# A change to a kernel

A Trainium2 kernel in raw Bass. Each change is traced through the code before it is run; then its result is given, and at the end why.

## The inputs

From the reference program:

~~~python
kernel_name = 'mk_perceiver_d1_seqx_r4_843d24'
~~~

The reference program's inputs, by name, type and shape:

~~~text
x: float32 [32, 64, 256]
ctx_768: float32 [32, 1601, 192]
L0_xattn_Wq: float32 [256, 1024]
L0_xattn_Wkv: float32 [192, 2048]
L0_xattn_Wproj: float32 [1024, 256]
L0_xattn_bproj: float32 [256]
L0_attn_W_in: float32 [1024, 256]
L0_attn_conv_w: float32 [512, 4]
L0_attn_conv_b: float32 [512]
L0_attn_W_xproj: float32 [33, 512]
L0_attn_A_log: float32 [16]
L0_attn_D_param: float32 [512]
L0_attn_W_out: float32 [256, 512]
L0_ffn_gW1: float32 [256, 256]
L0_ffn_gb1: float32 [256]
L0_ffn_gW2: float32 [8, 256]
L0_ffn_gb2: float32 [8]
L0_ffn_eW1: float32 [8, 1024, 256]
L0_ffn_eb1: float32 [8, 1024]
L0_ffn_eW2: float32 [8, 256, 1024]
L0_ffn_eb2: float32 [8, 256]
~~~

## The kernel

This version passes the check below. Parts that the changes do not touch are left out, as marked.

~~~python
from contextlib import ExitStack
import numpy as np
import concourse.bass as bass
from concourse import mybir
F32 = mybir.dt.float32
F16 = mybir.dt.float16
ALU = mybir.AluOpType
ACT = mybir.ActivationFunctionType
AX_X = mybir.AxisListType.X
P = 128
B, T, C = 32, 64, 256
J, CTX = 1601, 192
H, DK = 16, 64
HP = H // 2
PAIR_TOK = 2 * T
NPAIR = B // 2
# ... lines 17 to 20 left out
SCALE = DK ** -0.5
EPS = 1e-5
DI, DS, DC = 512, 16, 4
# ... lines 24 to 30 left out
class LayerNorm:
    def __init__(self, nc, ctx, tag, X, ident, psum, xT, nhalf, xn=None):
        def sb(name, shape):
            return ctx.enter_context(nc.sbuf_tensor(f"{tag}_{name}", shape, F32))
        def sem(name):
            return ctx.enter_context(nc.semaphore(f"{tag}_{name}"))
        self.X, self.ident, self.psum, self.xT, self.nhalf = X, ident, psum, xT, nhalf
        self.stats = sb("stats", [P, NPAIR, 6])
        self.diff = sb("diff", [P, NPAIR])
        self.var = sb("var", [P, NPAIR])
        self.mean = sb("mean", [P, NPAIR])
        self.rstd = sb("rstd", [P, NPAIR])
        self.xn = xn if xn is not None else sb("xn", [P, NPAIR, C])
        self.stats_done = sem("stats_done")
        self.var_done = sem("var_done")
        self.rstd_done = sem("rstd_done")
# ... lines 47 to 49 left out
        self.kept = sem("kept")
    def statistics(self, dve):
        st = self.stats
        with dve.Fori(0, NPAIR // 8) as i:
            for u in range(8):
                n = i * 8 + u
                dve.bn_stats(st[:, bass.ds(n, 1), :].rearrange("p a s -> p (a s)"),
                             self.X[:, bass.ds(n, 1), :].rearrange("p a c -> p (a c)")).then_inc(self.stats_done, 1)
        dve.wait_ge(self.stats_done, NPAIR)
        dve.tensor_tensor(self.diff[:, :], st[:, :, 1], st[:, :, 4], ALU.subtract).then_inc(self.stats_done, 1)
        dve.tensor_tensor(self.mean[:, :], st[:, :, 1], st[:, :, 4], ALU.add).then_inc(self.stats_done, 1)
        dve.tensor_tensor(self.var[:, :], st[:, :, 2], st[:, :, 5], ALU.add).then_inc(self.stats_done, 1)
        dve.wait_ge(self.stats_done, NPAIR + 1)
        dve.scalar_tensor_tensor(self.rstd[:, :], self.diff[:, :], 0.25, self.diff[:, :], ALU.mult,
                                 ALU.mult).then_inc(self.stats_done, 1)
        dve.wait_ge(self.stats_done, NPAIR + 4)
        dve.tensor_scalar(self.mean[:, :], self.mean[:, :], 0.5, None, ALU.mult).then_inc(self.stats_done, 1)
        dve.scalar_tensor_tensor(self.diff[:, :], self.var[:, :], 1.0 / C, self.rstd[:, :], ALU.mult,
                                 ALU.add).then_inc(self.stats_done, 1)
        dve.wait_ge(self.stats_done, NPAIR + 6)
        dve.tensor_scalar(self.var[:, :], self.diff[:, :], EPS, None, ALU.add).then_inc(self.var_done, 1)
    def vector(self, dve):
        self.statistics(dve)
        dve.wait_ge(self.rstd_done, 1)
        for n in range(NPAIR):
            dve.tensor_scalar(self.xn[:, n, :], self.X[:, n, :], self.mean[:, n:n + 1], self.rstd[:, n:n + 1],
                              ALU.subtract, ALU.mult).then_inc(self.normed, 1)
    def gpsimd(self, pool):
        pool.wait_ge(self.var_done, 1)
        pool.tensor_tensor(self.rstd[:, :], self.var[:, :], self.nhalf[:, :], ALU.pow).then_inc(self.rstd_done, 1)
    def turn(self, pe, g):
        pe.wait_ge(self.normed, 2 * g + 2)
        if g >= 4:
            pe.wait_ge(self.kept, g - 3)
# ... lines 84 to 88 left out
    def keep(self, act, g):
        act.wait_ge(self.turned, g + 1)
        act.activation(self.xT[:, :, 2 * g * P:(2 * g + 2) * P].rearrange("p k (n t) -> p k n t", n=2),
                       bank(self.psum, 4 + g % 4).rearrange("p (n k t) -> p k n t", n=2, k=2),
                       ACT.Copy).then_inc(self.kept, 1)
    def tensor(self, pe):
        for g in range(NPAIR // 2):
            self.turn(pe, g)
    def scalar(self, act):
        for g in range(NPAIR // 2):
# ... lines 99 to 101 left out
        half = Q0[:, :, :, :].rearrange("p s b n -> p (s b n)")
# ... lines 103 to 127 left out
def build(nc, a, out):
    with ExitStack() as top:
        def sem(name):
            return top.enter_context(nc.semaphore(name))
        def tensor_in(ctx):
            def sb(name, shape, dt=F32):
                return ctx.enter_context(nc.sbuf_tensor(name, shape, dt))
            return sb
        sb = tensor_in(top)
        psum = top.enter_context(nc.psum_tensor("psum", [P, 8 * 512], F32))
        X = sb("X", [P, NPAIR, C])
        ident = sb("ident", [P, P])
        nhalf = sb("nhalf", [P, NPAIR])
        xT = sb("xT", [P, 2, B * T + 2 * PAIR_TOK])
        XS = nc.dram_tensor("x_rows", (B * T, C), F32, kind="Internal").ap()
        with ExitStack() as mid:
            Q0 = tensor_in(mid)("Q0", [P, 4, 2, H * T], F16)
            ss = StateSpaceWeights(Q0, sem)
            attention(nc, a, sem, tensor_in, psum, X, ident, nhalf, xT, Q0, ss)
            state_space(nc, a, sem, tensor_in, psum, X, ident, nhalf, xT, XS, ss)
        experts(nc, a, out, sem, tensor_in, psum, X, ident, nhalf, xT)
# ... lines 149 to 155 stand in the diff
        qT = sb("qT", [P, HP, 2, PAIR_TOK], F16)
        Q = [Q0, sb("Q1", [P, 4, 2, H * T], F16)]
        yN = [sb(f"yN{i}", [P, JN, 2 * CTX], F16) for i in range(2)]
        yT = [sb(f"yT{i}", [P, 3, J + 1], F16) for i in range(2)]
        JH = 801
        PIECES, RING = 8, 3
        stage = [sb(f"stage{i}", [P, JH]) for i in range(RING)]
        prob = sb("prob", [P, J])
        ph = sb("ph", [P, JN * P], F16)
        pl = sb("pl", [P, JN * P], F16)
        hT = [sb(f"hT{i}", [P, JN, P], F16) for i in range(2)]
        lT = [sb(f"lT{i}", [P, JN, P], F16) for i in range(2)]
        Olo = sb("Olo", [P, CTX])
        Oh = [sb(f"Oh{i}", [P, 3 * P], F16) for i in range(2)]
        OT = sb("OT", [P, HP, 2, 3, P], F16)
        R = [sb(f"R{i}", [P, 2, 4, PAIR_TOK], F16) for i in range(2)]
        mx = sb("mx", [P, 4])
        nb = sb("nb", [P, 2])
        den = sb("den", [P, 4])
        rden = sb("rden", [P, 4])
        bpr = sb("bpr", [P, C])
# ... lines 177 to 188 stand in the diff
        psS = psum[:, 0:2048]
        psP = bank(psum, 4, C)
        psT = bank(psum, 5)
        psO = bank(psum, 6)
        psM = bank(psum, 7)
        wk_flat = WkD[:, :, :, :, :].rearrange("p w g h n -> p w (g h n)")
        CUTS = HP // 2
        def fold_bank(n):
            return bank(psum, 4 + n % 3).rearrange("p (g c) -> p g c", c=C)
# ... lines 198 to 231 left out
        NT = 16 * NPAIR
        BEHIND = 2
        def place(G):
            p, t = divmod(G, 16)
            b, tt = divmod(t, HP)
# ... lines 237 to 241 left out
        def half_cols(part):
            return slice(0, JH) if part % 2 == 0 else slice(JH, J)
        block = ctx.enter_context(nc.Block())
        @block.sync
        def _(sp):
            def load(K):
                be, part = divmod(K, PIECES)
                s, done = stage[K % RING], loaded[K % RING]
# ... lines 250 to 252 left out
                if part < 2:
                    cols = half_cols(part)
                    sp.dma_start(s[:, 0:cols.stop - cols.start], yt[0:P, cols]).then_inc(done, 16)
                elif part < 4:
                    cols = half_cols(part)
                    sp.dma_start(s[0:C1, 0:cols.stop - cols.start], yt[P:CTX, cols]).then_inc(done, 16)
                    sp.dma_start(s[C1:P, 0:cols.stop - cols.start], yt[P:CTX, cols]).then_inc(done, 16)
                elif part < 7:
                    m = 4 * (part - 4)
# ... lines 262 to 274 stand in the diff
            sp.dma_start(Wpr, a["Wproj"].rearrange("(g p) n -> p g n", p=P)).then_inc(wpr_in, 16)
# ... lines 276 to 281 stand in the diff
            def turn_o(G):
                p, t, b, tt = place(G)
                sp.wait_ge(o_kept, G + 1)
                if p:
                    sp.wait_ge(valued, 2 * (p - 1) + tt // 4 + 1)
                sp.dma_start_transpose(OT[:, tt, b, :, :], Oh[G % 2][:, :]).then_inc(o_turned[G % 2], 16)
            for G in range(NT + BEHIND + 1):
# ... lines 289 to 300 left out
                elif G < NT - 4:
                    if G == B * PIECES - PIECES - 2:
                        sp.wait_ge(scored, 2 * 16 * (NPAIR - 1))
# ... lines 304 to 307 left out
        def _(pool):
            def cut(K):
# ... lines 310 to 313 left out
                if be >= 2 and part == 0:
                    pool.wait_ge(scored, 2 * HP * (be - 1))
                if be >= 2 and part == 4:
                    pool.wait_ge(summed, HP * (be - 1))
                pool.wait_ge(loaded[K % RING], loaded_by(K))
                if part < 4:
                    cols = half_cols(part)
                    v = s[:, 0:cols.stop - cols.start]
                    if part < 2:
                        pool.tensor_copy(T_[:, 0, cols], v).then_inc(hi_cut, 1)
                        pool.wait_ge(hi_cut, K + 1)
                        pool.tensor_tensor(T_[:, 2, cols], v, T_[:, 0, cols], ALU.subtract).then_inc(piece_cut, 1)
                    else:
                        pool.tensor_copy(T_[:, 1, cols], v).then_inc(hi_cut, 1)
                        pool.wait_ge(hi_cut, K + 1)
                        pool.tensor_tensor(T_[0:C1, 1, cols], v[0:C1, :], T_[0:C1, 1, cols], ALU.subtract).then_inc(piece_cut, 1)
                else:
                    m, w, r = 4 * (part - 4), (4, 4, 4, 1)[part - 4], JR if part == 7 else P
                    v = s[0:r, 0:w * CTX].rearrange("p (m c) -> p m c", c=CTX)
                    pool.tensor_copy(N_[0:r, m:m + w, 0:CTX], v).then_inc(hi_cut, 1)
# ... lines 334 to 341 stand in the diff
            for G in range(NT):
                p, t = divmod(G, 16)
                if t == 8:
                    if p == 0:
# ... lines 346 to 373 stand in the diff
                    for h2 in range(2):
                        for w in range(2):
                            ins = pe.matmul(ps[:, (2 * c + h2) * P:(2 * c + h2 + 1) * P],
                                            WkD[:, w, g, h2, c * P:(c + 1) * P], qT[:, g, h2, :],
                                            start=(w == 0), stop=(w == 1))
                ins.then_inc(qk_done, 1)
            def score(G):
                p, t, b, tt = place(G)
                if tt == 0:
                    pe.wait_ge(piece_cut, PIECES * (G // HP) + 4)
                if t == 0:
                    pe.wait_ge(qk_lo, HP * (p + 1))
                if G:
                    pe.wait_ge(expd, G)
                for c in range(4):
                    lo, hi = 512 * c, min(J, 512 * (c + 1))
                    for n, (q, y) in enumerate([(0, 0), (1, 1), (0, 2), (2, 0), (3, 1)]):
                        ins = pe.matmul(psS[:, lo:hi], Q[p % 2][:, q, b, tt * P:(tt + 1) * P],
                                        yT[b][:, y, lo:hi], start=(n == 0), stop=(n == 4))
                    if c in (1, 3):
                        ins.then_inc(scored, 1)
            def gather(G):
                b = G // HP % 2
                if G % HP == 0:
                    pe.wait_ge(piece_cut, PIECES * (G // HP + 1))
# ... lines 399 to 409 left out
            def values(n):
                p, half = divmod(n, 2)
                for i in range(2):
                    pe.wait_ge(o_turned[i], 8 * (16 * p + HP + 4 * half + 4))
                for j in range(4):
                    g = 4 * half + j
                    for i, (s, w, part) in enumerate([(0, 0, 0), (2, 0, 0), (0, 1, 0), (1, 0, 1), (1, 1, 1)]):
                        for h2 in range(2):
                            cols = slice(h2 * DK, h2 * DK + DK)
                            ins = pe.matmul(psM[cols, j * P:(j + 1) * P].rearrange("p (b t) -> p b t", b=2),
                                            Wv16[:, w, g, part, cols], OT[:, g, :, s, cols], start=(i == 0), stop=(i == 4))
                ins.then_inc(valued, 1)
            def project(n):
# ... lines 423 to 426 left out
                for j in range(4):
                    for m, (o, w) in enumerate([(0, 0), (0, 1), (1, 0)]):
# ... lines 429 to 431 left out
            def turn_rows(g):
                pe.wait_ge(ln.normed, 2 * g + 2)
                for n in range(2):
                    for k in range(2):
                        ins = pe.transpose(psM[:, (2 * n + k) * P:(2 * n + k + 1) * P], xn[:, n, k * P:(k + 1) * P], ident[:, :])
                ins.then_inc(ln.turned, 1)
            def turn_next(g):
                pe.wait_ge(ln2.normed, 2 * g + 2)
                if g == 0:
                    pe.wait_ge(expd, NT)
                if g >= 4:
                    pe.wait_ge(ln2.kept, g - 3)
# ... lines 444 to 448 left out
                ins.then_inc(ln2.turned, 1)
            def fold(n):
# ... lines 451 to 456 left out
                for j in range(2):
# ... lines 458 to 460 left out
                    else:
                        for s in range(2):
                            pe.matmul(ps[:, j, 0:P], WvS[:, g, s, :], ident[:, :], start=(s == 0), stop=(s == 1))
                        for h2 in range(2):
                            cols = slice(h2 * DK, h2 * DK + DK)
                            for rows in (slice(0, C1), slice(C1, P)):
                                ins = pe.matmul(ps[rows, j, P + h2 * DK:P + h2 * DK + DK], WvS[:, g, 2, cols], ident[:, cols],
                                                start=True, stop=True)
# ... lines 469 to 477 stand in the diff
                if g in (0, 3):
                    pe.wait_ge(q_kept, g // 3 + 1)
                if g >= 4:
                    pe.wait_ge(qk_lo, g - 3)
                qk_group(g, bank(psum, (2 + g) % 4))
            for G in range(NT + BEHIND + 5):
# ... lines 484 to 495 left out
                if t == 4 and p:
                    if p + 1 < NPAIR:
                        pe.wait_ge(qk_lo, HP * (p + 1) + 2)
# ... lines 499 to 501 left out
                if t == 5 and p:
                    project(2 * p - 1)
                if t == 12 and p % 2 == 0 and p + 2 < NPAIR:
                    pe.wait_ge(qk_lo, HP * (p + 2))
                    turn_rows(p // 2 + 1)
                if t == 15 and G < NT:
# ... lines 508 to 514 stand in the diff
                if t in STEPS and p + 1 < NPAIR:
# ... lines 516 to 522 stand in the diff
                        pe.wait_ge(q_kept, 2 * p + 2 + i)
                    else:
                        pe.wait_ge(qk_lo, HP * (p + 1) + i - 2)
                        if t == 5 and p:
                            pe.wait_ge(r_kept, 2 * p)
                    if i < 2:
                        q_half(p + 1, i)
# ... lines 530 to 532 left out
        def _(act):
            def q_copy(n, ps=psM):
                half = n % 2
                act.wait_ge(q_done, n + 1)
                for h2 in range(2):
                    rows = slice(DK * h2, DK * h2 + DK)
                    ins = act.activation(qT[rows, 4 * half:4 * half + 4, h2, :], ps[rows, :].rearrange("p (g t) -> p g t", g=4),
                                         ACT.Copy)
                ins.then_inc(q_hi, 1)
            def qk_high(n, ps=psM):
                p, g = divmod(n, HP)
                act.wait_ge(qk_done, n + 1)
                for c in range(2):
                    ins = act.activation(Q[p % 2][:, c, :, 2 * g * T:(2 * g + 2) * T].rearrange("p b (h t) -> p h b t", h=2),
                                         ps[:, 2 * c * P:(2 * c + 2) * P].rearrange("p (h b t) -> p h b t", h=2, b=2),
                                         ACT.Copy)
# ... lines 549 to 555 left out
            def sum_low(G):
                act.wait_ge(summed, G + 1)
                act.wait_ge(recip, G + 1)
                act.activation(Olo[:, :], psO[:, CTX:2 * CTX], ACT.Copy, scale=rden[:, G % 4:G % 4 + 1]).then_inc(olo_kept, 1)
            def o_high(G):
# ... lines 561 to 563 left out
                act.activation(Oh[G % 2][:, 0:CTX], psT[:, 0:CTX], ACT.Copy).then_inc(o_hi, 1)
            def r_high(n):
                act.wait_ge(valued, n + 1)
                if n >= 2:
                    act.wait_ge(projected, n - 1)
                act.activation(R[n % 2][:, 0, :, :], psM.rearrange("p (g t) -> p g t", g=4), ACT.Copy).then_inc(r_hi, 1)
            def keep_next(g):
                act.wait_ge(ln2.turned, g + 1)
                act.activation(xT[:, :, 2 * g * P:(2 * g + 2) * P].rearrange("p k (n t) -> p k n t", n=2),
# ... lines 573 to 586 stand in the diff
                q_copy(half, bank(psum, half))
            for g in range(HP):
                qk_high(g, bank(psum, (2 + g) % 4))
            for G in range(NT + BEHIND + 5):
                p, t = divmod(G, 16)
                if G < NT:
                    exponentials(G)
# ... lines 594 to 604 left out
                if t == 12 and p % 2 == 0 and p + 2 < NPAIR:
# ... lines 606 to 608 left out
                if t in STEPS and p + 1 < NPAIR:
# ... lines 610 to 612 left out
                    else:
                        qk_high(HP * (p + 1) + i - 2)
        @block.vector
        def _(dve):
            def q_low(n, ps=psM):
                half = n % 2
                dve.wait_ge(q_hi, n + 1)
                for h2 in range(2):
                    rows, other = slice(DK * h2, DK * h2 + DK), slice(DK - DK * h2, P - DK * h2)
                    ins = dve.tensor_tensor(qT[other, 4 * half:4 * half + 4, h2, :], ps[rows, :].rearrange("p (g t) -> p g t", g=4),
                                            qT[rows, 4 * half:4 * half + 4, h2, :], ALU.subtract)
                ins.then_inc(q_kept, 1)
            def qk_low(n, ps=psM):
                p, g = divmod(n, HP)
                dve.wait_ge(qk_hi, n + 1)
                for c in range(2):
                    hi, lo = (Q[p % 2][:, s, :, 2 * g * T:(2 * g + 2) * T].rearrange("p b (h t) -> p h b t", h=2)
                              for s in (c, 2 + c))
                    ins = dve.tensor_tensor(lo, ps[:, 2 * c * P:(2 * c + 2) * P].rearrange("p (h b t) -> p h b t", h=2, b=2),
                                            hi, ALU.subtract)
                ins.then_inc(qk_lo, 1)
            def maximum(G):
                m = 2 * (G % 2)
                for n, (lo, hi) in enumerate([(0, 1024), (1024, J)]):
                    dve.wait_ge(scored, 2 * G + n + 1)
                    dve.tensor_reduce(mx[:, m + n:m + n + 1], psS[:, lo:hi], AX_X, ALU.max).then_inc(maxed, 1)
                dve.wait_ge(maxed, 2 * G + 2)
                dve.tensor_scalar(nb[:, G % 2:G % 2 + 1], mx[:, m:m + 1], mx[:, m + 1:m + 2], -SCALE,
                                  ALU.max, ALU.mult).then_inc(biased, 1)
# ... lines 642 to 649 left out
            def normalise(G):
# ... lines 651 to 653 left out
                dve.scalar_tensor_tensor(psT[:, 0:CTX], psO[:, 0:CTX], rden[:, G % 4:G % 4 + 1], Olo[:, :], ALU.mult,
                                         ALU.add).then_inc(normed, 1)
            def o_low(G):
                o = Oh[G % 2]
                dve.wait_ge(o_hi, G + 1)
                dve.tensor_tensor(o[:, CTX:2 * P], psT[:, P:CTX], o[:, P:CTX], ALU.subtract)
                dve.tensor_tensor(o[:, 2 * P:], psT[:, 0:P], o[:, 0:P], ALU.subtract).then_inc(o_kept, 1)
            def r_low(n):
                dve.wait_ge(r_hi, n + 1)
                dve.tensor_tensor(R[n % 2][:, 1, :, :], psM.rearrange("p (g t) -> p g t", g=4), R[n % 2][:, 0, :, :],
                                  ALU.subtract).then_inc(r_kept, 1)
# ... lines 665 to 689 stand in the diff
                    pair = 2 * g + n
                    dve.tensor_scalar(xn[:, n, :], X[:, pair, :], ln.mean[:, pair:pair + 1], ln.rstd[:, pair:pair + 1],
                                      ALU.subtract, ALU.mult).then_inc(ln.normed, 1)
            def wk_low(g):
                w = slice(512 * g, 512 * g + 512)
                dve.wait_ge(wk_hi, g // 4 + 1)
                dve.tensor_tensor(wk_flat[:, 1, w], Wk32[:, w], wk_flat[:, 0, w], ALU.subtract).then_inc(wk_lo, 1)
            def fold_low(n):
                dve.wait_ge(wvp_hi, n + 1)
                dve.tensor_tensor(folded(1, n), fold_bank(n), folded(0, n), ALU.subtract).then_inc(wvp_kept, 1)
            dve.memset(nhalf[:, :], -0.5).then_inc(half_set, 1)
# ... lines 701 to 710 stand in the diff
            for g in range(HP):
                qk_low(g, bank(psum, (2 + g) % 4))
            for G in range(NT + BEHIND + 5):
                p, t = divmod(G, 16)
                if G < NT:
                    maximum(G)
                    high(G)
# ... lines 718 to 720 left out
                if G == NT + 1:
                    dve.wait_ge(ln2.rstd_done, 1)
# ... lines 723 to 726 left out
                if G == NT + 3:
                    next_rows(range(8, NPAIR - 1))
                if BEHIND <= G < NT + BEHIND:
                    normalise(G - BEHIND)
                if G < 2:
                    for n in range(CUTS * G, CUTS * G + CUTS):
                        fold_low(n)
                if t == 4 and p:
# ... lines 735 to 742 stand in the diff
                        q_low(2 * p + 2 + i)
                    else:
                        qk_low(HP * (p + 1) + i - 2)
                if t == 6 and p:
                    dve.wait_ge(projected, 2 * p)
                    dve.wait_ge(x_biased, p)
                    dve.tensor_tensor(X[:, p - 1, :], psP, X[:, p - 1, :], ALU.add).then_inc(x_added, 1)
# ... lines 750 to 759 stand in the diff
    x_by_step = sem("x_by_step")
    x_stored = sem("x_stored")
    Dp, eA, ss_in = ss.Dp, ss.eA, ss.loaded
    GB = P // DS
    NG = B // GB
    GT = GB * T
# ... lines 766 to 768 left out
    with ExitStack() as ctx:
        sb = tensor_in(ctx)
        xD = sb("xD", [P, KD, B * T])
        zs = sb("zs", [P, KD, B * T])
        Xtm = sb("Xtm", [P, NG * TB, DI], F16)
        ABC = sb("ABC", [P, 3, NG, T])
        sel = sb("sel", [P, 8, P], F16)
        sel_in = sem("sel_in")
        ea_ready = sem("ea_ready")
        with ExitStack() as cs:
# ... lines 779 to 784 left out
            x16 = sbs("x16", [P, KD, TB, 2, 8 * GB], F16)
# ... lines 786 to 802 left out
            def _(sp):
                sp.dma_start(XS.rearrange("(n p) c -> p n c", p=P), X[:, :, :]).then_inc(x_stored, 16)
                by_batch = a["sel"].rearrange("(h t b) s m -> h b t s m", h=2, b=GB)
                for h in range(2):
                    for b in range(GB):
                        lo = 64 * h + 8 * b
                        sp.dma_start(sel[lo:lo + 8, :, :], by_batch[h, b]).then_inc(sel_in, 16)
                sp.wait_ge(x_stored, 16)
                rows = XS.rearrange("(b q j) c -> j b q c", q=T // 4, j=4)
                for j in range(4):
                    sp.dma_start(X[32 * j:32 * j + 32, :, :], rows[j]).then_inc(x_by_step, 16)
            def low(engine, g, tiles):
                engine.wait_ge(x_hi, g + 1)
                for k in tiles:
                    v = x16[:, k, :, :, :].rearrange("p c h (b t) -> p h b c t", b=GB)
                    ins = engine.tensor_tensor(v[:, 1], xs[g % 2][:, k, :].rearrange("p (b c t) -> p b c t", b=GB, c=TB),
                                               v[:, 0], ALU.subtract)
                ins.then_inc(x_lo, 1)
            @block.tensor
            def _(pe):
                def project(g, m):
# ... lines 824 to 829 left out
                    for k in (2, 3, 0, 1):
                        if m == 0 and g >= 2 and k == 0:
                            pe.wait_ge(xd_kept, g - 1)
                        for half in range(2):
                            ins = pe.matmul(bank(psum, 4 * m + k),
                                            Win[:, half, (4 * m + k) * P:(4 * m + k + 1) * P],
                                            xT[:, half, g * GT:(g + 1) * GT], start=(half == 0), stop=(half == 1))
                    ins.then_inc(in_done, 1)
                def turn(g, q):
                    half = bank(psum, 1 + q % 3).bitcast(F16)
# ... lines 840 to 855 left out
                def spread_dbl(first, last):
                    cols = slice(first * T, last * T)
                    for q in range(3):
                        for b in range(GB):
                            lo = (GB - 1 - b) * DS
                            ins = pe.matmul(psum[:, 2048 + q * NG * T + first * T:2048 + q * NG * T + last * T],
                                            spread[:, q, lo:lo + P], xd[:, first:last, b, :], start=(b == 0), stop=(b == GB - 1))
# ... lines 863 to 883 left out
            def _(act):
# ... lines 885 to 887 left out
                def copy_x(g):
# ... lines 889 to 891 left out
                    act.activation(xpad[:, :, :, DC - 1:],
                                   psum[:, 0:2048].rearrange("p (k b t) -> p k b t", k=KD, b=GB),
                                   ACT.Copy).then_inc(x_copied, 1)
                copy_x(0)
                for g in range(NG + 1):
# ... lines 897 to 900 left out
                    if g:
                        for q in range(4):
                            act.wait_ge(x_turned, 4 * (g - 1) + q + 1)
                            act.activation(Xtm[:, (g - 1) * TB + 2 * q:(g - 1) * TB + 2 * q + 2, :].rearrange("p a c -> p (a c)"),
                                           bank(psum, 1 + q % 3).bitcast(F16), ACT.Copy).then_inc(xtm_kept, 1)
                        act.wait_ge(xd_done, g)
                        act.activation(xd[:, g - 1, :, :].rearrange("p b t -> p (b t)"), psum[0:XR, 0:GT],
                                       ACT.Copy).then_inc(xd_kept, 1)
# ... lines 909 to 916 left out
                    if g < NG:
                        act.wait_ge(xs_done, g + 1)
                        for k in range(KD):
                            ins = act.activation(x16[:, k, :, 0, :].rearrange("p c (b t) -> p b c t", b=GB),
                                                 xs[g % 2][:, k, :].rearrange("p (b c t) -> p b c t", b=GB, c=TB), ACT.Copy)
                        ins.then_inc(x_hi, 1)
                        for k in range(KD):
                            act.activation(xD[:, k, g * GT:(g + 1) * GT], xs[g % 2][:, k, :], ACT.Copy, scale=Dp[:, k:k + 1])
                act.wait_ge(abc_done, 1)
                act.activation(ABC[:, :, :, :].rearrange("p q g t -> p (q g t)"), psum[:, 2048:2048 + 3 * NG * T],
                               ACT.Copy)
# ... lines 928 to 933 left out
            def _(dve):
                dve.wait_ge(ss_in, 128)
                for g in range(NG):
# ... lines 937 to 939 left out
                    for k in range(KD):
                        dve.tensor_scalar(xc[:, k, :].rearrange("p (b t) -> p b t", b=GB), xpad[:, k, :, DC - 1:],
                                          cw[:, k, DC - 1:DC], cb[:, k:k + 1], ALU.mult, ALU.add).then_inc(taps, 1)
                    for j in range(DC - 1):
                        if j == 1 and g:
                            low(dve, g - 1, (2, 3))
                        for k in range(KD):
                            dve.wait_ge(taps, 16 * g + 4 * j + k + 1)
                            v = xc[:, k, :].rearrange("p (b t) -> p b t", b=GB)
                            dve.scalar_tensor_tensor(v, xpad[:, k, :, j:j + T], cw[:, k, j:j + 1], v, ALU.mult,
                                                     ALU.add).then_inc(taps, 1)
# ... lines 951 to 955 left out
                    dve.tensor_tensor(xs[g % 2][:, :, :], xc[:, :, :], xs[g % 2][:, :, :], ALU.mult).then_inc(xs_done, 1)
# ... lines 957 to 965 left out
        h2 = [sb(f"h2_{g}", [P, DI]) for g in range(NG)]
# ... lines 967 to 998 left out
        def _(dve):
# ... lines 1000 to 1038 left out
            def own_c(f):
# ... lines 1040 to 1042 left out
                dve.tensor_tensor(lc, ABC[:, 1, :, 4 * f:4 * f + 4][:, :, :, None].to_broadcast([P, NG, 4, GB]),
                                  m8[:, :][:, None, None, :].to_broadcast([P, NG, 4, GB]), ALU.mult).then_inc(lc_done, 1)
            def gate(f):
                z = zs[:, :, :].rearrange("p k (g b t) -> p (k g) t b", g=NG, t=T)[:, :, 4 * f:4 * f + 4, :]
                dve.wait_ge(y_turned, f + 1)
                dve.tensor_tensor(z, psT.rearrange("p (k t b) -> p k t b", t=4, b=GB), z, ALU.mult).then_inc(gated, 1)
            def add(p):
# ... lines 1050 to 1052 left out
                dve.tensor_tensor(X[:, p, :], psW(p), X[:, p, :], ALU.add).then_inc(x2_added, 1)
            own_c(0)
            own_c(1)
            for t in range(T):
                f = t // 4
                for g in range(NG):
                    dve.wait_ge(u_done, NG * t + g + 1)
                    dve.wait_ge(h1_done, NG * t + g + 1)
                    dve.scalar_tensor_tensor(h2[g][:, :], psU[g], Bb[:, g, t:t + 1], h1[g][:, :], ALU.mult,
                                             ALU.add).then_inc(h2_done, 1)
# ... lines 1063 to 1072 left out
        def _(act):
# ... lines 1074 to 1079 left out
            def copy_sums(f):
# ... lines 1081 to 1083 left out
                act.activation(ysb[f % 2][:, :], psY[f % 2], ACT.Copy).then_inc(ysb_kept, 1)
# ... lines 1085 to 1093 left out
        def _(pool):
# ... lines 1095 to 1098 left out
            def through(i, g):
# ... lines 1100 to 1103 left out
                pool.tensor_tensor(o, z, x, ALU.add).then_inc(y_ready, 1)
# ... lines 1105 to 1166 left out
def experts(nc, a, out, sem, tensor_in, psum, X, ident, nhalf, xT):
    NQ = T // 4
    with ExitStack() as ctx:
        sb = tensor_in(ctx)
# ... lines 1171 to 1218 left out
        def cut(pool, st, j):
# ... lines 1220 to 1223 left out
            hi, lo = (v[st % 2][:, 4 * j:4 * j + 4, :].rearrange("p (k u) n -> p k (u n)", k=2) for v in (whi, wlo))
            pool.tensor_copy(hi, wrow).then_inc(hi_cut, 1)
            pool.wait_ge(hi_cut, n + 1)
            pool.tensor_tensor(lo, wrow, hi, ALU.subtract).then_inc(lo_cut, 1)
# ... lines 1228 to 1235 left out
        def keep_rows(act, st, j):
# ... lines 1237 to 1240 left out
            act.activation(wrow, psW.rearrange("p (k n) -> p k n", k=2), ACT.Copy).then_inc(row_kept, 1)
        with ExitStack() as cs:
# ... lines 1243 to 1255 left out
            ln = LayerNorm(nc, cs, "ln3", X, ident, psum, xT, nhalf, xn)
            block = cs.enter_context(nc.Block())
            @block.sync
            def _(sp):
# ... lines 1260 to 1267 left out
                for q in range(3):
                    sp.dma_start(eb1r[32 * q:32 * q + 32, :], a["eb1"][:, None, :].to_broadcast([E, 4, DFF])).then_inc(w_small, 16)
                    sp.dma_start(eb2r[32 * q:32 * q + 32, :], a["eb2"][:, None, :].to_broadcast([E, 4, C])).then_inc(w_small, 16)
# ... lines 1271 to 1284 left out
            def _(dve):
                ln.vector(dve)
                dve.wait_ge(w_small, 16 * 13)
                dve.tensor_reduce(first[:, :], ident[:, :].rearrange("p (g a) -> p a g", a=4), AX_X, ALU.add).then_inc(eb_done, 1)
# ... lines 1289 to 1291 left out
                dve.tensor_tensor(eb1s[64:96, :], eb1r[64:96, :], eb1s[64:96, :], ALU.subtract).then_inc(eb_done, 1)
                dve.tensor_tensor(eb2s[64:96, :], eb2r[64:96, :], eb2s[64:96, :], ALU.subtract).then_inc(eb_done, 1)
                for n in range(8):
                    c, m = divmod(n, 2)
                    dve.wait_ge(gate_relu, n + 1)
                    dve.tensor_reduce(hs[:, m, 16 * c:16 * c + 16], Hr[n % 4].rearrange("p (t b) -> p t b", b=B), AX_X,
                                      ALU.add).then_inc(gate_sum, 1)
                dve.wait_ge(g_mm, 1)
                dve.tensor_scalar(g32[:, :], psum[:, 1024:1024 + T], 1.0 / B, gb2[:, 0:1], ALU.mult,
                                  ALU.add).then_inc(g_step, 1)
# ... lines 1302 to 1304 left out
                dve.tensor_tensor(glo[:, :], g32[:, :], ghi[:, :], ALU.subtract).then_inc(g_step, 1)
                dve.wait_ge(g_step, 3)
                for g, cut in enumerate((ghi, glo)):
                    dve.tensor_tensor(Gbd[g][:, :, :], cut[:, :][:, :, None].to_broadcast([P, T, 4]),
                                      first[:, :][:, None, :].to_broadcast([P, T, 4]), ALU.mult).then_inc(g_step, 1)
            @block.tensor
            def _(pe):
                for g in range(4):
                    ln.turn(pe, g)
                for c in range(4):
                    pe.wait_ge(ln.kept, 2 * c + 2)
# ... lines 1316 to 1370 left out
        def mixed_out(st, u):
            s, cols = st % 4, slice(16 * u, 16 * u + 16)
# ... lines 1373 to 1378 left out
        def _(sp):
# ... lines 1380 to 1383 left out
            for q in range(0, NQ, 4):
                sp.wait_ge(added, 8 * (FT - 1) + q // 2 + 2)
                for j in range(4):
                    sp.dma_start(to[j][:, q:q + 4, :], X[32 * j:32 * j + 32, q:q + 4, :]).then_inc(stored, 16)
# ... lines 1388 to 1481 left out
        def _(act):
            def keep_mixed(st, v):
                act.wait_ge(mixed, 4 * st + v + 1)
                act.activation(mixed_out(st, 2 * v), mixed_in(0), ACT.Copy).then_inc(kept_even, 1)
            def keep_pre(ob, G):
# ... lines 1487 to 1489 left out
                act.activation(hpre[G % 2][:, :], apply_bank(G), ACT.Copy).then_inc(hpre_kept, 1)
# ... lines 1491 to 1510 left out
        def _(dve):
# ... lines 1512 to 1514 left out
            def add(ob, Q):
# ... lines 1516 to 1519 left out
                dve.tensor_tensor(x, apply_bank(4 + Q), x, ALU.add).then_inc(added, 1)
            def gate_rows(q):
                rows = slice(32 * q, 32 * q + 32)
                dve.tensor_scalar(Gexp[rows, :, :], (ghi, glo, ghi)[q][rows, :][:, :, None].to_broadcast([32, T, B]),
                                  first[rows, 0:1], None, ALU.mult).then_inc(g_rows, 1)
# ... lines 1525 to 1535 left out
def kernel(**inputs):
# ... lines 1537 to 1542 left out
    WkS = np.zeros((2, DK, HP, 2, 2 * P), np.float32)
    WvS = np.zeros((2, DK, HP, 3, P), np.float32)
    for h2 in range(2):
# ... lines 1546 to 1584 left out
~~~

## The check

Each version is built for the chip and then run in the instruction-level simulator with its race detector on. The run must end, and the outputs must be finite and agree with the reference within bounds. A version can fail by a data race, a semaphore race, a deadlock, NaN or inf, wrong values, a read of memory that it has not written, or a refusal by the build. The simulator fills memory that was never written with NaN and refuses most reads of bytes that still belong to an earlier tile. The race detector takes semaphore waits and drains, with what follows from them, as order. Queue order serves between TensorE's matmuls and transposes, except in the row-tile case below; on another engine it does not order a compute instruction's write after an earlier compute instruction's read, whatever the distance. It also counts as data races, when nothing orders them, two engines on one PSUM bank and 32-partition quadrant, reads included; two matmuls from different row tiles of one tiling mode into one bank and quadrant; and two Pool instructions in which different Q7 cores both read or both write the same 16 partitions, the cores being counted from each operand's start partition. A wait on an engine's compute instruction covers its earlier compute instructions. Most reads of SBUF or PSUM bytes last written under another tensor's name are refused, padding included.

## Change 1, to the kernel above

~~~diff
--- before.py
+++ after.py
@@ -149,7 +149,8 @@
 def attention(nc, a, sem, tensor_in, psum, X, ident, nhalf, xT, Q0, ss):
     with ExitStack() as ctx:
         sb = tensor_in(ctx)
-        Wq = sb("Wq", [P, 2, H * DK])
+        Wq16 = sb("Wq16", [P, 2, 2, H * DK], F16)
+        xh = sb("xh", [P, 2, 2, 2 * PAIR_TOK], F16)
         WkD = sb("WkD", [P, 2, HP, 2, 2 * P], F16)
         Wv16 = sb("Wv16", [P, 2, HP, 2, P], F16)
         Wp16 = sb("Wp16", [P, 2, HP, C], F16)
@@ -177,12 +178,14 @@
         Wk32 = Q[1][:, :, :, :].rearrange("p s b n -> p (s b n)").bitcast(F32)
         WvS = Wk32[:, 0:HP * 3 * P].rearrange("p (g s n) -> p g s n", g=HP, s=3)
         Wpr = yN[1][:, :, :].rearrange("p n c -> p (n c)")[:, 0:2 * HP * C].bitcast(F32).rearrange("p (g c) -> p g c", g=HP)
+        Wq32 = OT[:, :, :, :, :].rearrange("p g b s n -> p (g b s n)").bitcast(F32)[:, 0:2 * H * DK].rearrange("p (k n) -> p k n", k=2)
         xn = xT[:, :, B * T:]
         ln = LayerNorm(nc, ctx, "ln1", X, ident, psum, xT, nhalf, xn)
         ln2 = LayerNorm(nc, ctx, "ln2", X, ident, psum, xT, nhalf, xn)
         XN2 = [v.bitcast(F32)[:, 0:9 * C].rearrange("p (n c) -> p n c", c=C)
                for v in (yN[0][:, :, :].rearrange("p n c -> p (n c)"), yT[0][:, :, :].rearrange("p s j -> p (s j)"))]
-        x_in, w_in, wk_in, bias_in = sem("x_in"), sem("w_in"), sem("wk_in"), sem("bias_in")
+        x_in, x_rest, w_in, wk_in, bias_in = sem("x_in"), sem("x_rest"), sem("w_in"), [sem("wk_in0"), sem("wk_in1")], sem("bias_in")
+        wq_hi, wq_lo, rows_hi, rows_kept = sem("wq_hi"), sem("wq_lo"), sem("rows_hi"), sem("rows_kept")
         half_set, wk_hi, wk_lo, x_biased = sem("half_set"), sem("wk_hi"), sem("wk_lo"), sem("x_biased")
         wpr_in, wvs_in = sem("wpr_in"), sem("wvs_in")
         wvp_done, wvp_hi, wvp_kept = sem("wvp_done"), sem("wvp_hi"), sem("wvp_kept")
@@ -262,13 +265,15 @@
                     sp.dma_start(s[:, 0:4 * CTX].rearrange("p (m c) -> p m c", c=CTX), yn[:, m:m + 4, :]).then_inc(done, 16)
                 else:
                     sp.dma_start(s[0:JR, 0:CTX], a["ctxR"][be]).then_inc(done, 16)
-            sp.dma_start(X[:, :, :], a["x"].rearrange("(n p) c -> p n c", p=P)).then_inc(x_in, 16)
+            rows = a["x"].rearrange("(n p) c -> p n c", p=P)
+            sp.dma_start(X[:, 0:2, :], rows[:, 0:2, :]).then_inc(x_in, 16)
+            sp.dma_start(Wq32, a["Wq"].rearrange("(k p) n -> p k n", p=P)).then_inc(w_in, 16)
             sp.dma_start(ident[:, :], a["ident"]).then_inc(x_in, 16)
             Wk4 = Wk32.rearrange("p (g h n) -> p g h n", g=HP, h=2)
-            for h2 in range(2):
-                for rows in (slice(0, DK), slice(DK, P)):
-                    sp.dma_start(Wk4[rows, :, h2, :], a["WkS"][h2 * DK:(h2 + 1) * DK, :, h2, :]).then_inc(wk_in, 16)
-            sp.dma_start(Wq[:, :, :], a["Wq"].rearrange("(k p) n -> p k n", p=P)).then_inc(w_in, 16)
+            for g in (0, 4):
+                for h2 in range(2):
+                    for half in (slice(0, DK), slice(DK, P)):
+                        sp.dma_start(Wk4[half, g:g + 4, h2, :], a["WkS"][h2 * DK:(h2 + 1) * DK, g:g + 4, h2, :]).then_inc(wk_in[g // 4], 16)
             for K in range(RING):
                 load(K)
             sp.dma_start(bpr[:, :], a["bproj"].partition_broadcast(P)).then_inc(bias_in, 16)
@@ -276,6 +281,7 @@
             load(RING)
             sp.wait_ge(wk_lo, HP)
             sp.dma_start(WvS, a["WvS"]).then_inc(wvs_in, 16)
+            sp.dma_start(X[:, 2:, :], rows[:, 2:, :]).then_inc(x_rest, 16)
             for K in range(RING + 1, PIECES + 2):
                 load(K)
             sp.wait_ge(pad_set, 2)
@@ -334,8 +340,10 @@
                     pool.wait_ge(hi_cut, K + 1)
                     pool.tensor_tensor(N_[0:r, m:m + w, CTX:], v, N_[0:r, m:m + w, 0:CTX], ALU.subtract).then_inc(piece_cut, 1)
             pool.wait_ge(half_set, 1)
-            ln.gpsimd(pool)
-            pool.wait_ge(wk_lo, HP)
+            def factor(norm, n, cols):
+                pool.wait_ge(norm.var_done, n)
+                pool.tensor_tensor(norm.rstd[:, cols], norm.var[:, cols], nhalf[:, cols], ALU.pow).then_inc(norm.rstd_done, 1)
+            factor(ln, 1, slice(0, 2))
             for K in range(PIECES):
                 cut(K)
             cut(PIECES)
@@ -346,28 +354,26 @@
                         pool.wait_ge(bias_in, 16)
                     pool.wait_ge(ln.normed, 2 * (p // 2) + 2)
                     pool.tensor_tensor(X[:, p, :], X[:, p, :], bpr[:, :], ALU.add).then_inc(x_biased, 1)
+                if G == 6:
+                    factor(ln, 2, slice(2, NPAIR))
                 if G == NT - 6:
-                    pool.wait_ge(ln2.var_done, 1)
-                    pool.tensor_tensor(ln2.rstd[:, 0:NPAIR - 1], ln2.var[:, 0:NPAIR - 1], nhalf[:, 0:NPAIR - 1],
-                                       ALU.pow).then_inc(ln2.rstd_done, 1)
+                    factor(ln2, 1, slice(0, NPAIR - 1))
                 pool.wait_ge(hi_kept, G + 1)
                 if G:
                     pool.wait_ge(lo_turned, 16 * G)
                 pool.tensor_tensor(pl[:, 0:J], prob[:, :], ph[:, 0:J], ALU.subtract).then_inc(lo_kept, 1)
                 if G + PIECES + 1 < B * PIECES:
                     cut(G + PIECES + 1)
-            pool.wait_ge(ln2.var_done, 2)
-            pool.tensor_tensor(ln2.rstd[:, NPAIR - 1:], ln2.var[:, NPAIR - 1:], nhalf[:, NPAIR - 1:],
-                               ALU.pow).then_inc(ln2.rstd_done, 1)
+            factor(ln2, 2, slice(NPAIR - 1, NPAIR))
         @block.tensor
         def _(pe):
             def q_half(pair, half, ps=psM):
                 for g in range(4):
-                    for k in range(2):
+                    for n, (w, x, k) in enumerate([(0, 0, 0), (0, 0, 1), (0, 1, 0), (0, 1, 1), (1, 0, 0), (1, 0, 1)]):
                         ins = pe.matmul(ps[:, g * P:(g + 1) * P],
-                                        Wq[:, k, (4 * half + g) * P:(4 * half + g + 1) * P],
-                                        xT[:, k, pair * PAIR_TOK:(pair + 1) * PAIR_TOK],
-                                        start=(k == 0), stop=(k == 1))
+                                        Wq16[:, w, k, (4 * half + g) * P:(4 * half + g + 1) * P],
+                                        xh[:, x, k, pair % 2 * PAIR_TOK:(pair % 2 + 1) * PAIR_TOK],
+                                        start=(n == 0), stop=(n == 5))
                 ins.then_inc(q_done, 1)
             def qk_group(g, ps=psM):
                 for c in range(2):
@@ -469,9 +475,9 @@
                 ins.then_inc(wvp_done, 1)
             pe.wait_ge(x_in, 32)
             turn_rows(0)
-            pe.wait_ge(ln.kept, 1)
-            pe.wait_ge(w_in, 16)
+            pe.wait_ge(rows_kept, 1)
             for half in range(2):
+                pe.wait_ge(wq_lo, half + 1)
                 q_half(0, half, bank(psum, half))
             for g in range(HP):
                 pe.wait_ge(wk_lo, g + 1)
@@ -508,7 +514,7 @@
                     if p + 1 < NPAIR:
                         pe.wait_ge(qk_lo, HP * (p + 2))
                         if p % 2 == 0 and p + 2 < NPAIR:
-                            pe.wait_ge(ln.kept, p // 2 + 2)
+                            pe.wait_ge(rows_kept, p // 2 + 2)
                     else:
                         pe.wait_ge(r_kept, 2 * p)
                     values(2 * p)
@@ -516,7 +522,7 @@
                     i = STEPS.index(t)
                     if i == 0:
                         pe.wait_ge(qk_lo, HP * (p + 1))
-                        pe.wait_ge(ln.kept, (p + 1) // 2 + 1)
+                        pe.wait_ge(rows_kept, (p + 1) // 2 + 1)
                         if p:
                             pe.wait_ge(r_kept, 2 * p - 1)
                     elif i < 3:
@@ -573,14 +579,18 @@
                                bank(psum, g % 4).rearrange("p (n k t) -> p k n t", n=2, k=2), ACT.Copy).then_inc(ln2.kept, 1)
             def keep_rows(g):
                 act.wait_ge(ln.turned, g + 1)
-                act.activation(xT[:, :, 2 * g * P:(2 * g + 2) * P].rearrange("p k (n t) -> p k n t", n=2),
-                               psM.rearrange("p (n k t) -> p k n t", n=2, k=2), ACT.Copy).then_inc(ln.kept, 1)
+                act.activation(xh[:, 0, :, :].rearrange("p k (n t) -> p k n t", n=2),
+                               psM.rearrange("p (n k t) -> p k n t", n=2, k=2), ACT.Copy).then_inc(rows_hi, 1)
             def fold_high(n):
                 act.wait_ge(wvp_done, n + 1)
                 act.activation(folded(0, n), fold_bank(n), ACT.Copy).then_inc(wvp_hi, 1)
-            act.wait_ge(wk_in, 64)
+            act.wait_ge(w_in, 16)
+            for half in range(2):
+                w = slice(512 * half, 512 * half + 512)
+                act.activation(Wq16[:, 0, :, w], Wq32[:, :, w], ACT.Copy).then_inc(wq_hi, 1)
             for half in range(2):
                 w = slice(2048 * half, 2048 * half + 2048)
+                act.wait_ge(wk_in[half], 64)
                 act.activation(wk_flat[:, 0, w], Wk32[:, w], ACT.Copy).then_inc(wk_hi, 1)
             keep_rows(0)
             for half in range(2):
@@ -665,25 +675,37 @@
             def next_stats(pair):
                 dve.wait_ge(x_added, pair + 1)
                 dve.bn_stats(ln2.stats[:, pair, :], X[:, pair, :]).then_inc(ln2.stats_done, 1)
-            def next_factors(cols, done):
-                st = ln2.stats
-                diff, var, mean, rstd = (v[:, cols] for v in (ln2.diff, ln2.var, ln2.mean, ln2.rstd))
-                dve.wait_ge(ln2.stats_done, done)
-                dve.tensor_tensor(diff, st[:, cols, 1], st[:, cols, 4], ALU.subtract).then_inc(ln2.stats_done, 1)
-                dve.tensor_tensor(mean, st[:, cols, 1], st[:, cols, 4], ALU.add).then_inc(ln2.stats_done, 1)
-                dve.tensor_tensor(var, st[:, cols, 2], st[:, cols, 5], ALU.add).then_inc(ln2.stats_done, 1)
-                dve.wait_ge(ln2.stats_done, done + 1)
-                dve.scalar_tensor_tensor(rstd, diff, 0.25, diff, ALU.mult, ALU.mult).then_inc(ln2.stats_done, 1)
-                dve.wait_ge(ln2.stats_done, done + 4)
-                dve.tensor_scalar(mean, mean, 0.5, None, ALU.mult).then_inc(ln2.stats_done, 1)
-                dve.scalar_tensor_tensor(diff, var, 1.0 / C, rstd, ALU.mult, ALU.add).then_inc(ln2.stats_done, 1)
-                dve.wait_ge(ln2.stats_done, done + 6)
-                dve.tensor_scalar(var, diff, EPS, None, ALU.add).then_inc(ln2.var_done, 1)
+            def factors(norm, cols, done):
+                st = norm.stats
+                diff, var, mean, rstd = (v[:, cols] for v in (norm.diff, norm.var, norm.mean, norm.rstd))
+                dve.wait_ge(norm.stats_done, done)
+                dve.tensor_tensor(diff, st[:, cols, 1], st[:, cols, 4], ALU.subtract).then_inc(norm.stats_done, 1)
+                dve.tensor_tensor(mean, st[:, cols, 1], st[:, cols, 4], ALU.add).then_inc(norm.stats_done, 1)
+                dve.tensor_tensor(var, st[:, cols, 2], st[:, cols, 5], ALU.add).then_inc(norm.stats_done, 1)
+                dve.wait_ge(norm.stats_done, done + 1)
+                dve.scalar_tensor_tensor(rstd, diff, 0.25, diff, ALU.mult, ALU.mult).then_inc(norm.stats_done, 1)
+                dve.wait_ge(norm.stats_done, done + 4)
+                dve.tensor_scalar(mean, mean, 0.5, None, ALU.mult).then_inc(norm.stats_done, 1)
+                dve.scalar_tensor_tensor(diff, var, 1.0 / C, rstd, ALU.mult, ALU.add).then_inc(norm.stats_done, 1)
+                dve.wait_ge(norm.stats_done, done + 6)
+                dve.tensor_scalar(var, diff, EPS, None, ALU.add).then_inc(norm.var_done, 1)
             def next_rows(pairs):
                 for pair in pairs:
                     dve.tensor_scalar(XN2[pair // 9][:, pair % 9, :], X[:, pair, :], ln2.mean[:, pair:pair + 1],
                                       ln2.rstd[:, pair:pair + 1], ALU.subtract, ALU.mult).then_inc(ln2.normed, 1)
+            def row_stats(pairs):
+                for pair in pairs:
+                    dve.bn_stats(ln.stats[:, pair, :], X[:, pair, :]).then_inc(ln.stats_done, 1)
+            def rows_low(g):
+                dve.wait_ge(rows_hi, g + 1)
+                hi, lo = (xh[:, h, :, :].rearrange("p k (n t) -> p k n t", n=2) for h in range(2))
+                dve.tensor_tensor(lo, psM.rearrange("p (n k t) -> p k n t", n=2, k=2), hi, ALU.subtract).then_inc(rows_kept, 1)
+            def wq_low(half):
+                w = slice(512 * half, 512 * half + 512)
+                dve.wait_ge(wq_hi, half + 1)
+                dve.tensor_tensor(Wq16[:, 1, :, w], Wq32[:, :, w], Wq16[:, 0, :, w], ALU.subtract).then_inc(wq_lo, 1)
             def normal_rows(g):
+                dve.wait_ge(ln.rstd_done, 2 if g else 1)
                 if g:
                     dve.wait_ge(ln.turned, g)
                 for n in range(2):
@@ -701,10 +723,15 @@
             dve.memset(ph[:, J:], 0.0).then_inc(pad_set, 1)
             dve.memset(pl[:, J:], 0.0).then_inc(pad_set, 1)
             dve.wait_ge(x_in, 32)
-            ln.statistics(dve)
-            dve.wait_ge(ln.rstd_done, 1)
+            row_stats(range(2))
+            factors(ln, slice(0, 2), 2)
+            wq_low(0)
             normal_rows(0)
-            for g in range(HP):
+            wq_low(1)
+            for g in range(4):
+                wk_low(g)
+            rows_low(0)
+            for g in range(4, HP):
                 wk_low(g)
             q_low(0, bank(psum, 0))
             q_low(1, bank(psum, 1))
@@ -735,8 +762,16 @@
                     r_low(2 * p - 1)
                 if t == 11 and p % 2 == 0 and p + 2 < NPAIR:
                     normal_rows(p // 2 + 1)
+                if t == 12 and p % 2 == 0 and p + 2 < NPAIR:
+                    rows_low(p // 2 + 1)
                 if t == 15 and G < NT:
                     r_low(2 * p)
+                if 2 <= G < 6:
+                    if G == 2:
+                        dve.wait_ge(x_rest, 16)
+                    row_stats(range(4 * G - 6, min(4 * G - 2, NPAIR)))
+                    if G == 5:
+                        factors(ln, slice(2, NPAIR), NPAIR + 6)
                 if t in STEPS and p + 1 < NPAIR:
                     i = STEPS.index(t)
                     if i < 2:
@@ -750,10 +785,10 @@
                 if t == 7 and 0 < p < NPAIR:
                     next_stats(p - 1)
                 if G == NT - 8:
-                    next_factors(slice(0, NPAIR - 1), NPAIR - 1)
+                    factors(ln2, slice(0, NPAIR - 1), NPAIR - 1)
                 if G == NT + 6:
                     next_stats(NPAIR - 1)
-                    next_factors(slice(NPAIR - 1, NPAIR), NPAIR + 6)
+                    factors(ln2, slice(NPAIR - 1, NPAIR), NPAIR + 6)
                     dve.wait_ge(ln2.rstd_done, 2)
                     next_rows(range(NPAIR - 1, NPAIR))
 def state_space(nc, a, sem, tensor_in, psum, X, ident, nhalf, xT, XS, ss):
~~~

### Trace

**Step 1, the diff in order.**
- Allocation: `Wq` [P,2,1024] F32 (8192 B) goes. `Wq16` F16 (2·2·1024·2 = 8192 B) and `xh` F16 (2·2·256·2 = 2048 B) come.
- Aliases: `Wq32` is an F32 view of `OT`.
- Semaphores: `x_rest`, two `wk_in`, `wq_hi`, `wq_lo`, `rows_hi`, `rows_kept`.
- SP: X pairs 0-1 first, then Wq, ident and Wk in eight pieces. X pairs 2-15 come after `wk_lo` 8.
- Pool: `factor` at three kinds of place. The `wk_lo` wait before `cut(0)` is gone.
- PE: `q_half` does six fp16 matmuls per group. `ln.kept` waits become `rows_kept`, and `w_in` becomes `wq_lo`.
- ACT: `keep_rows` writes `xh` hi from bank 7; Wq high halves are added.
- DVE: `factors`, `row_stats`, `rows_low`, `wq_low`; a new startup order; new work at t == 12 and at G = 2..5.

**Step 2, space.** Bytes per partition: X 16384, ident 512, nhalf 64, xT 18432, Q0 16384, Wq16 8192, xh 2048, WkD 16384, Wv16 8192, Wp16 8192, qT 4096, Q1 16384. With JN = 13: yN 19968, yT 19224, stage 9612, prob 6404, ph and pl 6656, hT and lT 13312. Then Olo 768, Oh 1536, OT 12288, R 4096, bpr 1024, two norms 1280, small tensors 56. The sum is 211488. Rounding each to 32 B adds 224, giving 211712. The Trainium skill's SBUF page gives about 208 KiB usable, 212992 B. About 1280 B remain, so the printed tensors fit.

**Step 3, `Wq32` inside `OT`.** OT holds 6144 F16 = 3072 F32, and the view takes 2048. It is written by DMA under the name OT, and ACT waits `w_in` 16 before reading. Can the first `dma_start_transpose(OT...)` overwrite it during a read? SP waits `o_kept` 1, a DVE increment issued after both `wq_low` calls, and these waited `wq_hi` 1 and 2 from ACT. Both readers are covered.

**Step 4, Wk pieces.** `wk_in[0]` and `wk_in[1]` each receive 4·16 = 64. Flat columns 0:2048 are g 0..3 (512 each), exactly the first four DMAs. `wk_low(g)` waits `wk_hi` g//4+1. The values match.

**Step 5, startup for a cycle.** DVE: `x_in` 32 (X 0:2 and ident), stats, `var_done` 1; Pool returns `rstd_done` 1. `wq_low(0)` needs only ACT's copy. `normal_rows(0)` gives `ln.normed` 2, and PE turns into bank 7. ACT does both Wq halves, both Wk halves, then `keep_rows(0)`. DVE does `wk_low(0..3)`, then `rows_low(0)` waiting `rows_hi` 1. ACT needs nothing from DVE beyond `normed` 2 through PE, and SP issues all Wk DMAs with no wait. PE then has `rows_kept` 1 and `wq_lo` 1, 2. `load(RING)` may wait for Pool's first cuts, but those need only `rstd` work and loads already issued. No loop forms.

**Step 6, counts in `factors`.** ln: 2 bn_stats, done = 2, three ops reach 5, the next 6 (wait done+4 = 6), two more 8 (wait done+6 = 8). Later `row_stats` ranges: G=2 2..5, G=3 6..9, G=4 10..13, G=5 14..15, fourteen in all, reaching 22 = NPAIR+6. ln2: 15+6+1 = 22. One engine raises each, in order. Diff is read before the second write to it, and done+4 covers that read.

**Step 7, removed Pool wait on `wk_lo`.** `cut(0..7)` writes `yT[0]` and `yN[0]`, and `cut(8)` writes `yT[1]`. Wk32 lies in Q1, Wpr in `yN[1]`. Does an early cut now hit Wpr? The first write to `yN[1]` is K = 12, at G = 3, after `hi_kept` 4. If `hi_kept` is raised in DVE's `high(3)`, it follows every `fold_low` of G < 2 and so PE's fold reads; the lines of `high` are left out, but the removed wait (`wk_lo` 8, before Wpr was used) never supplied that order. The removal exposes no printed buffer.

**Step 8, late X rows.** Who reads X pair 2 or higher before `x_rest`? `row_stats` at G = 2 waits `x_rest` 16. `normal_rows(1)` runs at G = 11 on the same engine. Pool's bias add for p = 2 waits `normed` 4, and for p = 1 `normed` 2, with X pair 1 in the first DMA. The bias write to X therefore follows the bn_stats reads through `normed`. SP issues `x_rest` once `wk_lo` is 8, before anything depending on G = 2.

**Step 9, Pool at G = 6.** `factor(ln, 2, ...)` waits `var_done` 2, raised by DVE at the end of G = 5. DVE then needs `scored` for G = 5 and `summed` for G = 3, which use Pool's output up to G = 5 at most. DVE's `normal_rows(1)` waits `rstd_done` 2, satisfied at Pool's G = 6, and g = 0 waits 1. No circle.

**Step 10, `xh` reuse.** It holds one group of two pairs. Group 1 (pairs 2, 3) is turned at p = 0, t = 12, after PE waits `qk_lo` 16, so `q_half(1)` is complete. ACT's overwrite waits `turned` 2, a PE increment covering those matmuls. DVE's lo write waits `rows_hi` 2. Does the ACT write race DVE's earlier read of hi in `rows_low(0)`? PE waited `rows_kept` 1 before; that orders it. Middle: p = 2 turns pairs 4, 5 after `q_half(3)`. Last: p = 12 turns 14, 15, making `rows_kept` 8; p = 14 waits (15//2)+1 = 8.

**Step 11, bank 7.** ACT reads it, then DVE after `rows_hi`. The next PE write there, `values` at t = 15, waits `rows_kept` p//2+2, which covers both readers. At startup the other work uses banks 0-6, and the first `q_half` in STEPS waits `rows_kept` 1. No bank overlap.

**Step 12, `rows_low` at t = 12 as a stall.** PE's `turn_rows` needs `qk_lo` 16, which DVE raises in steps before t = 12, since PE's wait stands ahead of its own STEPS block. After `rows_low`, DVE's printed work at t = 12 holds nothing that ACT's or PE's turn needs. ACT's lines 594 to 604 are left out. The normalise work for G = 10 is ahead of `rows_low` on DVE.

**Step 13, values.** Terms: hi·hi, Whi·xlo, Wlo·xhi, each over k = 0, 1, `start` on n = 0 only and `stop` on 5. Dropping lo·lo leaves roughly 2^-22 relative error. The layouts agree: psM (n k t) to xh k, (n t); the slice `pair % 2 * 128` picks n. Operands are SBUF fp16, the output F32 in PSUM.

**Step 14, `ln.kept`.** Nothing raises it for ln1 now. Every printed waiter moved to `rows_kept`; hidden lines cannot be judged. xT's main part is now written first by `keep_next`, and no printed reader comes before.

**Step 15, weighing.** No fault was found. The riskiest new access is the reuse of `xh`, closed by `pe.wait_ge(qk_lo, HP * (p + 2))` together with `rows_kept`. The thin space margin is the remaining doubt. The forecast is a pass.

Verdict before the run: it passes the check (chance of passing: 84 in 100).

### Result

The version passed the check.

## Why change 1 passed

A near version failed with a semaphore race:

~~~text
SemaphoreRace: Activation (I-21436) waits for semaphore $118 wk_in >= 64, which can be met by SP (I-55) (incremented it to 16), SP (I-56) (incremented it to 32), SP (I-57) (incremented it to 48), SP (I-58) (incremented it to 64) and also by SP (I-59) (incremented it to 80), SP (I-60) (incremented it to 96), SP (I-61) (incremented it to 112), SP (I-62) (incremented it to 128): on hardware the wait may pass after either.
~~~

From that version to this one:

~~~diff
--- before.py
+++ after.py
@@ -185,5 +185,5 @@
         XN2 = [v.bitcast(F32)[:, 0:9 * C].rearrange("p (n c) -> p n c", c=C)
                for v in (yN[0][:, :, :].rearrange("p n c -> p (n c)"), yT[0][:, :, :].rearrange("p s j -> p (s j)"))]
-        x_in, x_rest, w_in, wk_in, bias_in = sem("x_in"), sem("x_rest"), sem("w_in"), sem("wk_in"), sem("bias_in")
+        x_in, x_rest, w_in, wk_in, bias_in = sem("x_in"), sem("x_rest"), sem("w_in"), [sem("wk_in0"), sem("wk_in1")], sem("bias_in")
         wq_hi, wq_lo, rows_hi, rows_kept = sem("wq_hi"), sem("wq_lo"), sem("rows_hi"), sem("rows_kept")
         half_set, wk_hi, wk_lo, x_biased = sem("half_set"), sem("wk_hi"), sem("wk_lo"), sem("x_biased")
@@ -274,5 +274,5 @@
                 for h2 in range(2):
                     for half in (slice(0, DK), slice(DK, P)):
-                        sp.dma_start(Wk4[half, g:g + 4, h2, :], a["WkS"][h2 * DK:(h2 + 1) * DK, g:g + 4, h2, :]).then_inc(wk_in, 16)
+                        sp.dma_start(Wk4[half, g:g + 4, h2, :], a["WkS"][h2 * DK:(h2 + 1) * DK, g:g + 4, h2, :]).then_inc(wk_in[g // 4], 16)
             for K in range(RING):
                 load(K)
@@ -591,5 +591,5 @@
             for half in range(2):
                 w = slice(2048 * half, 2048 * half + 2048)
-                act.wait_ge(wk_in, 64 * half + 64)
+                act.wait_ge(wk_in[half], 64)
                 act.activation(wk_flat[:, 0, w], Wk32[:, w], ACT.Copy).then_inc(wk_hi, 1)
             keep_rows(0)
~~~

The Wk load was most exposed. The change turns four DMAs and one `act.wait_ge(wk_in, 64)` into eight DMAs and two waits, so ACT can copy columns 0:2048 before the second half lands. All eight are issued from SP with no wait between them.

Two lines keep this right: `.then_inc(wk_in[g // 4], 16)` and `act.wait_ge(wk_in[half], 64)`. Each semaphore gets exactly 4·16 = 64, so a full 64 can only mean that its own four DMAs have landed. Those are groups 0..3, which are columns 0:2048, or groups 4..7.

The near version kept one `wk_in` and waited for `64 * half + 64`. Its message says the wait for 64 can be met by I-55 to I-58 and also by I-59 to I-62. The total was 128, so only the second wait had a unique meaning.

The message states the rule. The Trainium skill's DMA page gives the same one for the chip: completions of different DMAs are not ordered by their queue, and two in flight on one semaphore can fill each other's count. ACT could then copy Wk columns that have not arrived; wrong values on a chip are likely, not run. The kernel before the change was safe with one semaphore because its only wait asked for the full 64 of four DMAs.

The trace in hindsight. The forecast was right. Step 4 decided it: 4·16 = 64 on each of `wk_in[0]` and `wk_in[1]`, with columns 0:2048 matched to the first four DMAs. It checked the totals but never said why two semaphores are needed, that later DMAs could fill a shared count, and step 15 named the `xh` reuse as the riskiest place instead. Step 7 rests partly on the left-out body of `high`, step 12 on left-out ACT lines, step 14 on unseen waiters, and step 2 on an unprinted `JN`, taken as 13. The pass settles for the simulator that space suffices, that no hidden line still waits on `ln.kept` for ln1, and that the `t == 12` work does not deadlock.

To carry over. When one batch of DMAs on a semaphore is split so that an engine waits for part of it, check that every DMA able to raise that semaphore before the wait is one the wait needs, or has its increment ordered after those the wait counts. Where nothing orders them, a threshold below the total in flight does not say which DMAs have landed.
